# A change to a kernel

A Trainium2 kernel in raw Bass. Each change is traced through the code before it is run; then its result is given, and at the end why.

## The inputs

From the reference program:

~~~python
kernel_name = 'mk_flamingo_gated_d4_seqx_r4_73cd3e'
~~~

The reference program's inputs, by name, type and shape:

~~~text
x: float32 [16, 128, 256]
ctx_1024: float32 [16, 128, 256]
mask_BxSxS2_ik1: int32 [16, 128, 128]
g_xattn: float32 [4]
g_ffn: float32 [4]
L0_ffn_norm1_w: float32 [256]
L0_ffn_Wq: float32 [256, 256]
L0_ffn_Wk: float32 [256, 64]
L0_ffn_Wv: float32 [256, 64]
L0_ffn_Wo: float32 [256, 256]
L0_ffn_norm2_w: float32 [256]
L0_ffn_router_w: float32 [256, 8]
L0_ffn_router_b: float32 [8]
L0_ffn_W1: float32 [8, 256, 1024]
L0_ffn_b1: float32 [8, 1024]
L0_ffn_W2: float32 [8, 256, 1024]
L0_ffn_b2: float32 [8, 1024]
L0_ffn_W3: float32 [8, 1024, 256]
L0_ffn_b3: float32 [8, 256]
L1_xattn_Wq: float32 [256, 256]
L1_xattn_bq: float32 [256]
L1_xattn_Wk: float32 [256, 256]
L1_xattn_bk: float32 [256]
L1_xattn_Wv: float32 [256, 256]
L1_xattn_bv: float32 [256]
L1_xattn_Wo: float32 [256, 256]
L1_xattn_bo: float32 [256]
L1_ffn_sg_w: float32 [512, 256]
L1_ffn_su_w: float32 [512, 256]
L1_ffn_sd_w: float32 [256, 512]
L1_ffn_router_w: float32 [8, 256]
L1_ffn_routing_bias: float32 [8]
L1_ffn_wg: float32 [8, 512, 256]
L1_ffn_wu: float32 [8, 512, 256]
L1_ffn_wd: float32 [8, 256, 512]
L2_xattn_w_sim: float32 [768]
L2_xattn_b_sim: float32 [1]
L2_xattn_W_qv: float32 [1024, 256]
L2_xattn_b_qv: float32 [256]
L2_ffn_clip_x: float32 [1]
L2_ffn_clip_down: float32 [1]
L2_ffn_w_gate: float32 [704, 256]
L2_ffn_w_up: float32 [704, 256]
L2_ffn_w_down: float32 [256, 704]
L3_xattn_gamma: float32 [256]
L3_xattn_beta: float32 [256]
L3_ffn_Wg: float32 [4, 256]
L3_ffn_bg: float32 [4]
L3_ffn_Wi: float32 [1024, 256]
L3_ffn_Wo: float32 [256, 1024]
L3_ffn_A: float32 [4, 4, 256]
L3_ffn_B: float32 [4, 1024, 4]
~~~

## The kernel

This version passes the check below. Parts that the changes do not touch are left out, as marked.

~~~python
from contextlib import ExitStack
import numpy as np
import concourse.bass as bass
from concourse import mybir
ALU = mybir.AluOpType
ACT = mybir.ActivationFunctionType
AX = mybir.AxisListType.X
F32 = mybir.dt.float32
BF16 = mybir.dt.bfloat16
F32R = mybir.dt.float32r
I32 = mybir.dt.int32
U32 = mybir.dt.uint32
B, S, D = 16, 128, 256
P = 128
# ... lines 15 to 23 left out
BANK = 512
# ... lines 25 to 28 left out
C_IDENT, C_DECAY, C_COS, C_SIN, C_CAUSAL, C_LESS, C_HEAD, C_IOTA, C_END = (
    0, 128, 256, 384, 512, 640, 768, 776, 792)
def shape_constants():
# ... lines 32 to 43 left out
    c[:, C_LESS:C_LESS + P] = t[:, None] < t[None, :]
# ... lines 45 to 55 left out
def build(nc, I, out):
    top = ExitStack()
    names = {}
    layer_sems = []
    def sb_in(ctx, name, shape, dt=F32):
        return ctx.enter_context(nc.sbuf_tensor(name, shape, dt))
    def sem(name):
        names[name] = names.get(name, 0) + 1
        assert names[name] == 1, name
        handle = nc.alloc_semaphore(name=name)
        layer_sems.append(handle)
        return handle
    def end_layer():
        nc.clear_and_free_semaphores(list(layer_sems))
        nc.all_engine_barrier()
        layer_sems.clear()
    with top:
        X = sb_in(top, "X", [P, B, D])
        Z = sb_in(top, "Z", [P, B, D])
        CONST = sb_in(top, "CONST", [P, C_END])
        IDB = sb_in(top, "IDB", [P, P], BF16)
        GATES = sb_in(top, "GATES", [P, 8])
        STATS = sb_in(top, "STATS", [P, B, 6])
        MV = sb_in(top, "MV", [P, B, 2])
        RSTD = sb_in(top, "RSTD", [P, B])
        SMALL = sb_in(top, "SMALL", [P, 4, B])
        PS = top.enter_context(nc.psum_tensor("PS", [P, NB, BANK], F32))
        TOKENS = nc.dram_tensor("rows_by_token", (T, D), F32, kind="Internal").ap()
        YT = nc.dram_tensor("results_by_choice", (2 * T + ROUTED * SLOTS, D), F32, kind="Internal").ap()
        ZT = None
        def new_zt(ctx):
            nonlocal ZT
            names["ZT"] = names.get("ZT", 0) + 1
            ZT = sb_in(ctx, f"ZT{names['ZT']}", [P, KD, T])
        IDENT = CONST[:, C_IDENT:C_IDENT + P]
        RND = sb_in(top, "RND", [P, 1])
        s_const = sem("const_loaded")
        s_ctx, s_ctxT = (nc.alloc_semaphore(name=n) for n in ("ctx_loaded", "ctxT_loaded"))
        context = ExitStack()
        CTX = sb_in(context, "CTX", [P, B, D])
        CTXT = sb_in(context, "CTXT", [P, KD, T])
        def stats(b, src):
            return nc.vector.bn_stats(STATS[:, b, :], src[:, b, :])
        def load():
            PARTS = 4
            s_x = [sem(f"x_loaded{n}") for n in range(PARTS)]
            s_xs, s_gate = sem("x_stats"), sem("gates_done")
            part = lambda n: slice(n * B // PARTS, (n + 1) * B // PARTS)
            with nc.Block() as block:
                @block.sync
                def _(sp):
                    for n in range(PARTS):
                        sp.dma_start(X[:, part(n), :], I["x"][part(n)].rearrange("b s d -> s b d")).then_inc(s_x[n], 16)
                    sp.dma_start(CONST[:, :], I["consts"]).then_inc(s_const, 16)
                    for i, g in enumerate(("g_xattn", "g_ffn")):
                        sp.dma_start(GATES[:, 4 * i:4 * i + 4], I[g + "_rows"]).then_inc(s_const, 16)
                    sp.dma_start(CTX[:, :, :], I["ctx_1024"].rearrange("b s d -> s b d")).then_inc(s_ctx, 16)
                    sp.dma_start(CTXT[:, :, :], I["ctx_T"].rearrange("(k p) t -> p k t", p=P)).then_inc(s_ctxT, 16)
                @block.scalar
                def _(act):
                    act.wait_ge(s_const, 48)
                    nc.scalar.activation(GATES[:, :], GATES[:, :], ACT.Tanh).then_inc(s_gate, 1)
                @block.vector
                def _(dve):
                    for n in range(PARTS):
                        dve.wait_ge(s_x[n], 16)
                        for b in range(B)[part(n)]:
                            stats(b, X).then_inc(s_xs, 1)
                    dve.wait_ge(s_const, 48)
                    nc.vector.tensor_copy(IDB[:, :], IDENT).then_inc(s_gate, 1)
        def pair_bank(i, dt):
            v = PS[:, i, :]
            if dt == BF16:
                v = v.bitcast(BF16)[:, 0:BANK]
            return v.rearrange("p (k b s) -> p k b s", k=KD, b=2)
        def pair_target(dst, i):
            return dst[:, :, 2 * i * S:(2 * i + 2) * S].rearrange("p k (b s) -> p k b s", b=2)
        def turn_pair(i, src, ident):
            for k in range(KD):
                for j in range(2):
# ... lines 136 to 141 stand in the diff
                sem(f"{tag}_{n}") for n in ("stats", "var", "sd", "rstd", "z_dve", "z_act", "turned",
                                            "zt_dve", "zt_act", "loaded"))
            HB = B // 2
            half = lambda h: slice(h * HB, (h + 1) * HB)
            with nc.Block() as block:
                @block.sync
                def _(sp):
                    for dst, array in loads:
                        sp.dma_start(dst, array).then_inc(s_ld, 16)
                    if loads:
                        sp.wait_ge(s_ld, 16 * len(loads))
# ... lines 153 to 159 stand in the diff
                @block.vector
                def _(dve):
                    c = Chain(dve, s_stats)
                    def variance(h):
                        if not have_stats:
                            for b in range(h * HB, (h + 1) * HB):
                                c.step(stats(b, src))
                        at = c.n - HB
                        for n, b in enumerate(range(h * HB, (h + 1) * HB)):
                            if not have_stats:
                                dve.wait_ge(s_stats, at + n + 1)
                            c.step(nc.vector.bn_aggr(MV[:, b, :], STATS[:, b, :]))
                        c.wait()
                        nc.vector.tensor_scalar(SMALL[:, 0, half(h)], MV[:, half(h), 1], LN_EPS, None,
                                                ALU.add).then_inc(s_var, 1)
                    def rstd(h):
                        dve.wait_ge(s_sd, h + 1)
                        c.step(nc.vector.reciprocal(RSTD[:, half(h)], SMALL[:, 1, half(h)]))
                        c.wait()
                        nc.vector.scalar_tensor_tensor(out=SMALL[:, 2, half(h)], in0=MV[:, half(h), 0], scalar=-1.0,
                                                       in1=RSTD[:, half(h)], op0=ALU.mult,
                                                       op1=ALU.mult).then_inc(s_ok, 1)
                    def normalise(h):
                        for b in range(h * HB, (h + 1) * HB, 2):
                            nc.vector.tensor_scalar(Z[:, b, :], src[:, b, :], MV[:, b, 0:1], RSTD[:, b:b + 1],
                                                    ALU.subtract, ALU.mult).then_inc(s_zd, 1)
                    def out(h):
                        if turned:
                            for i in range(h * HB // 2, (h + 1) * HB // 2, 2):
                                dve.wait_ge(s_tr, i + 1)
                                nc.vector.tensor_copy(pair_target(ZT, i), pair_bank(i, F32)).then_inc(s_td, 1)
                    variance(0)
                    if have_stats:
                        variance(1)
                    rstd(0)
                    normalise(0)
                    if not have_stats:
                        variance(1)
                    rstd(1)
                    normalise(1)
                    out(0)
                    if rms:
                        c.step(nc.vector.tensor_tensor(SMALL[:, 0, :], MV[:, :, 1], RSTD[:, :], ALU.mult))
                        c.wait()
                        c.step(nc.vector.tensor_tensor(SMALL[:, 0, :], SMALL[:, 0, :], RSTD[:, :], ALU.mult))
                        c.wait()
                        nc.vector.tensor_scalar(SMALL[:, 0, :], SMALL[:, 0, :], RMS_EPS, None,
                                                ALU.add).then_inc(s_var, 1)
                        dve.wait_ge(s_sd, 3)
                        nc.vector.reciprocal(SMALL[:, 3, :], SMALL[:, 1, :]).then_inc(s_ok, 1)
                    out(1)
                @block.scalar
                def _(act):
                    def deviation(h):
                        act.wait_ge(s_var, h + 1)
                        nc.scalar.activation(SMALL[:, 1, half(h)], SMALL[:, 0, half(h)], ACT.Sqrt).then_inc(s_sd, 1)
                    def normalise(h):
                        act.wait_ge(s_ok, h + 1)
                        for b in range(h * HB + 1, (h + 1) * HB, 2):
                            nc.scalar.activation(Z[:, b, :], src[:, b, :], ACT.Identity, bias=SMALL[:, 2, b:b + 1],
                                                 scale=RSTD[:, b:b + 1]).then_inc(s_za, 1)
                    def out(h):
                        if turned:
                            for i in range(h * HB // 2 + 1, (h + 1) * HB // 2, 2):
                                act.wait_ge(s_tr, i + 1)
                                nc.scalar.copy(pair_target(ZT, i), pair_bank(i, F32)).then_inc(s_ta, 1)
                    deviation(0)
                    if have_stats:
                        deviation(1)
                    normalise(0)
                    if not have_stats:
                        deviation(1)
                    normalise(1)
                    if rms:
                        act.wait_ge(s_var, 3)
                        nc.scalar.activation(SMALL[:, 1, :], SMALL[:, 0, :], ACT.Sqrt).then_inc(s_sd, 1)
                    out(0)
                    out(1)
        def transpose_all(tag, src, dst, ident=None, loads=()):
            s_tr, s_even, s_odd, s_ld = (sem(f"{tag}_{n}") for n in ("turned", "out_dve", "out_act", "loaded"))
# ... lines 240 to 262 left out
        def project(tag, W, sources, jobs_of, ones=None, loads=(), combine=None):
            BLOCKS = T // BANK
# ... lines 265 to 269 left out
            with nc.Block() as block:
# ... lines 271 to 277 left out
                def _(pe):
                    if loads:
                        pe.wait_ge(s_ld, 16 * len(loads))
                    for j, (n, (src, at, cols, r, eng, _)) in enumerate(jobs):
                        if j >= NB:
                            pe.wait_ge(s_dve if jobs[j - NB][1][4] == "dve" else s_act, emptied(j - NB))
                        for k in range(KD):
                            if r is None:
                                ins = nc.tensor.matmul(PS[:, j % NB, :], W[:, k, at:at + cols],
                                                       sources[src][:, k, n * BANK:(n + 1) * BANK],
                                                       start=(k == 0), stop=(k == KD - 1))
                            else:
                                tok = n * BANK + r * S
# ... lines 291 to 323 left out
        def cols_job(src, at, dst, c, n, bias=None):
            def empty(bank):
                target = dst[:, c, n * BANK:(n + 1) * BANK]
# ... lines 327 to 330 left out
        def values_job(src, at, V, heads, n, r, bias=None):
            def empty(bank):
                target = V[:, n * (BANK // S) + r, :, 0:DH]
# ... lines 334 to 338 left out
        def decay_layer():
            with ExitStack() as c:
# ... lines 341 to 343 left out
                with nc.Block() as block:
# ... lines 345 to 351 left out
                    def _(pe):
                        for j in range(B // 2):
                            pe.wait_ge(s_sq, j + 1)
                            nc.tensor.matmul(PS[:, j, :], CONST[:, C_DECAY:C_DECAY + P], SQ[:, 2 * j:2 * j + 2, :],
# ... lines 356 to 379 left out
        def attention_core(tag, QT, KT, V, AO, groups, causal):
            with ExitStack() as c:
                ER, PR, KR = 4, 2, 3
                KBD = sb_in(c, f"{tag}_KBD", [P, KR, 4, P])
                E = sb_in(c, f"{tag}_E", [P, ER, 2 * BANK])
                PT = sb_in(c, f"{tag}_PT", [P, PR, 2 * BANK])
# ... lines 386 to 388 left out
                OS = sb_in(c, f"{tag}_OS", [P, BANK])
# ... lines 390 to 398 left out
                with nc.Block() as block:
                    @block.gpsimd
                    def _(pool):
                        for h in range(STEPS):
# ... lines 403 to 405 left out
                            nc.gpsimd.tensor_tensor(
# ... lines 407 to 409 left out
                                CONST[:, C_HEAD:C_HEAD + 4].rearrange("p (h o) -> p h o", o=1)
# ... lines 411 to 413 left out
                    def _(pe):
                        if causal:
                            pe.wait_ge(s_cm, 1)
                        def scores(h):
# ... lines 418 to 421 left out
                            if causal:
                                for half in range(2):
                                    nc.tensor.matmul(bank(h, half), IDB[:, :], CM[:, :, :], start=True, stop=False)
# ... lines 425 to 469 left out
                    def _(dve):
                        nc.vector.memset(OT, 0.0).then_inc(s_clear, 1)
                        if causal:
                            nc.vector.tensor_copy(
                                CM[:, :, :], CONST[:, C_CAUSAL:C_CAUSAL + P].rearrange("p (o s) -> p o s", o=1)
# ... lines 475 to 526 left out
        def l0_attention():
            layernorm("l0a_ln", rms=True, have_stats=True)
            with ExitStack() as c:
                new_zt(c)
                AO = sb_in(c, "l0a_AO", [P, B, D])
                with ExitStack() as c2:
# ... lines 533 to 535 left out
                    with ExitStack() as c3:
                        W = sb_in(c3, "l0a_W", [P, KD, 2 * D + NG * DH])
                        XR = AO
                        with ExitStack() as c4:
# ... lines 540 to 546 left out
                            with nc.Block() as block:
# ... lines 548 to 557 left out
                                HB = B // 2
                                half = lambda h: slice(h * HB, (h + 1) * HB)
                                parity = lambda h, par: (ZS[:, half(h), :]
                                                         .rearrange("p b (i two) -> p b two i", two=2)[:, :, par, :])
                                table = lambda n: (CS[:, n, :].rearrange("p (o i) -> p o i", o=1)
                                                   .broadcast_to([P, HB, P]))
                                @block.vector
                                def _(dve):
                                    dve.wait_ge(s_n, 16)
                                    we = N1[:, :].rearrange("p (i two) -> p two i", two=2)
                                    for n, (tab, par) in enumerate(((C_COS, 0), (C_SIN, 1), (C_SIN, 0), (C_COS, 1))):
                                        nc.vector.tensor_tensor(CS[:, n, :], CONST[:, tab:tab + P], we[:, par, :],
# ... lines 570 to 574 left out
                                    def products(h):
                                        dve.wait_ge(s_za, (h + 1) * HB // 2)
                                        dve.wait_ge(s_zs, (h + 1) * HB // 2)
# ... lines 578 to 602 left out
                                def _(pool):
                                    pool.wait_ge(s_cs, 4)
                                    for h in range(2):
                                        pool.wait_ge(s_za, (h + 1) * HB // 2)
                                        pool.wait_ge(s_zs, (h + 1) * HB // 2)
# ... lines 608 to 614 left out
                        project("l0a_qkv", W[:, :, :], [ZT], lambda n: (
                            [cols_job(0, 0, QT, k, n) for k in range(KD)]
                            + [cols_job(0, D, KT, k, n) for k in range(KD)]
                            + [values_job(0, 2 * D, V, NG, n, r) for r in range(BANK // S)]), ones=V[:, :, :, DH])
# ... lines 619 to 669 left out
        class KeysValues:
# ... lines 671 to 678 left out
            def pe(self, pe, lo, hi):
                for u in range(lo, hi):
# ... lines 681 to 683 left out
                    for k in range(KD):
                        if what == "k":
                            block, c = n // KD, n % KD
                            ins = nc.tensor.matmul(self.bank(u), l1["WKV"][:, k, c * P:(c + 1) * P],
                                                   CTXT[:, k, block * BANK:(block + 1) * BANK],
# ... lines 689 to 693 left out
            def act(self, act, lo, hi):
                for u in range(lo, hi):
                    what, n = self.UNITS[u]
                    act.wait_ge(self.s_full, u - self.lo + 1)
                    if what == "k":
                        block, c = n // KD, n % KD
                        ins = nc.scalar.activation(l1["KT"][:, c, block * BANK:(block + 1) * BANK], self.bank(u),
# ... lines 701 to 707 left out
        def l1_queries(QT, WO, BO):
            GR, GB = 4, 4
            with ExitStack() as c:
# ... lines 711 to 720 left out
                with nc.Block() as block:
# ... lines 722 to 771 left out
                    def _(act):
# ... lines 773 to 785 left out
                        def queries(g):
                            for k in range(KD):
                                act.wait_ge(s_q, KD * g + k + 1)
                                nc.scalar.activation(QT[:, k, g * BANK:(g + 1) * BANK], qb(k), ACT.Identity,
# ... lines 790 to 799 left out
                    def _(pe):
                        kv.pe(pe, kv.lo, kv.hi)
                        kv.end(pe)
                        for g in range(GR):
# ... lines 804 to 815 left out
                            for k in range(KD):
                                if g >= 1:
                                    pe.wait_ge(s_qt, KD * (g - 1) + k + 1)
                                for j in range(KD):
                                    ins = nc.tensor.matmul(qb(k), WQ[:, j, k * P:(k + 1) * P],
                                                           ZT[:, j, g * BANK:(g + 1) * BANK],
# ... lines 822 to 879 left out
        def top_two(s_chain_name, c, dve, SRC, M8, IX, IXF, OH, experts):
# ... lines 881 to 888 left out
            iota = CONST[:, C_IOTA:C_IOTA + experts].rearrange("p (o e) -> p o e", o=1).broadcast_to([P, B, experts])
# ... lines 890 to 894 left out
        def route(tag, RW, bias_rows, gating, gate, W12, ROWS, TAB, TE, expert_tiles, weights, fill=None):
            E8 = 8
            with ExitStack() as c:
# ... lines 898 to 935 left out
                with nc.Block() as block:
                    @block.tensor
                    def _(pe):
# ... lines 939 to 946 left out
                        nc.tensor.matmul(rank, CONST[:, C_LESS:C_LESS + P], A[:, :, :],
# ... lines 948 to 1459 left out
                        for j in range(3):
                            gather_from(0, j)
                            pool.wait_ge(s_from, j + 1)
                            gather(j)
                        turns(pool, tile)
                        pool.wait_ge(s_to, tiles)
                        pool.wait_ge(s_ycopy, tiles)
                        put(LAST[1])
                        for par in range(2):
                            pool.wait_ge(s_store[par], 16 * R * ((tiles + 1 - par) // 2))
        class Combine:
            RING = 8
            def __init__(self, c, tag, W12):
                self.W12 = W12
                self.GA = sb_in(c, f"{tag}_GA", [P, self.RING, 2, D])
                self.s_g = [sem(f"{tag}_gathered{r}") for r in range(self.RING)]
                self.s_used, self.s_st = (sem(f"{tag}_{n}") for n in ("used", "stats"))
            def load(self, sp):
                by_block = YT[0:2 * T, :].rearrange("(k b p) d -> b p k d", k=2, p=P)
                for b in range(B):
                    if b >= self.RING:
                        sp.wait_ge(self.s_used, 2 * (b - self.RING + 1))
                    sp.dma_start(self.GA[:, b % self.RING, :, :], by_block[b]).then_inc(self.s_g[b % self.RING], 16)
            def x_stats(self, dve, b):
                dve.wait_ge(self.s_used, 2 * b + 2)
                stats(b, X).then_inc(self.s_st, 1)
            def sequence(self, dve, b):
                for k in range(2):
                    if k:
                        dve.wait_ge(self.s_used, 2 * b + 1)
                    else:
                        dve.wait_ge(self.s_g[b % self.RING], 16 * (b // self.RING + 1))
                    nc.vector.scalar_tensor_tensor(out=X[:, b, :], in0=self.GA[:, b % self.RING, k, :],
                                                   scalar=self.W12[:, k, b:b + 1], in1=X[:, b, :],
                                                   op0=ALU.mult, op1=ALU.add).then_inc(self.s_used, 1)
                    if k == 0 and b >= 1:
                        self.x_stats(dve, b - 1)
            def end(self, dve):
                self.x_stats(dve, B - 1)
        def l0_moe():
            c = carried
            W12 = sb_in(c, "l0m_W12", [P, 2, B])
            TAB = SlotTables(c, "l0m")
            l1_tiles()
            l1["W12"] = W12
            kv = KeysValues("l1a_kv", 0, KeysValues.BEHIND)
            with ExitStack() as c1:
                TE = sb_in(c1, "l0m_TE", [P, ROUTED], I32)
                weights = ExpertWeights(c1, "l0m_e", 1024, I["l0_up"], I["l0_down"], TE,
                                        (I["l0_b12"], I["l0_b3_rows"]))
                with ExitStack() as c2:
                    new_zt(c2)
                    XN = sb_in(c2, "l0m_XN", [P, B, D])
                    N2 = sb_in(c2, "l0m_N2", [P, D])
                    RW = sb_in(c2, "l0m_RW", [P, KD, 8])
                    RB = sb_in(c2, "l0m_RB", [P, 8])
                    s_w, s_st, s_sd, s_n, s_tr, s_zt, s_one, s_kv = (
                        sem(f"l0m_{n}") for n in ("w", "steps", "sd", "normed", "turned", "zt", "ones", "kv_loaded"))
                    with nc.Block() as block:
                        @block.sync
                        def _(sp):
                            sp.dma_start(N2[:, :], I["norm2_rows"]).then_inc(s_w, 16)
                            sp.dma_start(RB[:, :], I["l0_rb_rows"]).then_inc(s_w, 16)
                            sp.dma_start(RW[:, :, :],
                                         I["L0_ffn_router_w"].rearrange("(k p) n -> p k n", p=P)).then_inc(s_w, 16)
                            for i, w in enumerate("kv"):
                                sp.dma_start(l1["WKV"][:, :, i * D:(i + 1) * D],
                                             I[f"l1_w{w}_t"].rearrange("(k p) n -> p k n", p=P)).then_inc(s_kv, 16)
                            sp.dma_start(l1["BC"][:, :, :], I["l1_bias_cols"]).then_inc(s_kv, 16)
                            sp.wait_ge(s_w, 48)
                            sp.wait_ge(s_kv, 48)
                        @block.gpsimd
                        def _(pool):
                            nc.gpsimd.memset(l1["V"][:, :, :, DH], 1.0).then_inc(s_one, 1)
                        @block.scalar
                        def _(act):
                            act.wait_ge(s_st, 1)
                            nc.scalar.activation(SMALL[:, 2, :], SMALL[:, 1, :], ACT.Sqrt).then_inc(s_sd, 1)
                            for i in range(B // 2):
                                act.wait_ge(s_tr, i + 1)
# ... lines 1540 to 1546 stand in the diff
                        def _(dve):
                            nc.vector.tensor_scalar(SMALL[:, 1, :], SMALL[:, 0, :], 1.0 / D, RMS_EPS,
                                                    ALU.mult, ALU.add).then_inc(s_st, 1)
                            dve.wait_ge(s_sd, 1)
                            nc.vector.reciprocal(SMALL[:, 3, :], SMALL[:, 2, :]).then_inc(s_st, 1)
                            dve.wait_ge(s_st, 2)
                            dve.wait_ge(s_w, 48)
                            for b in range(B):
                                nc.vector.scalar_tensor_tensor(out=XN[:, b, :], in0=Z[:, b, :],
                                                               scalar=SMALL[:, 3, b:b + 1], in1=N2[:, :],
                                                               op0=ALU.mult, op1=ALU.mult).then_inc(s_n, 1)
                    route("l0m_r", RW, RB[:, :], "softmax", 4, W12, XN, TAB, TE, ROUTED, weights, kv)
                expert_tiles("l0m_e", weights, TAB, kv, Z.rearrange("p b d -> p (b d)"))
        def l1_moe():
            with ExitStack() as c:
                W12 = sb_in(c, "l1m_W12", [P, 2, B])
                TAB = SlotTables(c, "l1m")
                TE = sb_in(c, "l1m_TE", [P, ROUTED], I32)
                new_zt(c)
                shared = SharedExpert(c, "l1m_sh", 512, 5)
                with ExitStack() as c1:
                    weights = ExpertWeights(c1, "l1m_e", 512, I["l1_up"], I["l1_down"], TE, None)
                    with ExitStack() as c2:
                        RW = sb_in(c2, "l1m_RW", [P, KD, 8])
                        RB = sb_in(c2, "l1m_RB", [P, 8])
                        SU = sb_in(c2, "l1m_SU", [P, KD, 2, 512])
                        SD = sb_in(c2, "l1m_SD", [P, 4, D])
                        layernorm("l1m_ln", have_stats=True, turned=True, loads=[
                            (RB[:, :], I["l1_rb_rows"]),
                            (RW[:, :, :], I["l1_rw_t"].rearrange("(k p) n -> p k n", p=P)),
                            (SU[:, :, :, :], I["l1_shared_up"]), (SD[:, :, :], I["l1_shared_down"])])
                        route("l1m_r", RW, RB[:, :], "sigmoid", 5, W12, Z, TAB, TE, ROUTED, weights)
                        shared.run("l1m_sh1", 0, B // 2, split=(SU, SD))
                    expert_tiles("l1m_e", weights, TAB)
                combine = Combine(c, "l1m_c", W12)
                shared.run("l1m_sh2", B // 2, B, on_sp=combine.load, combine=combine)
        class SharedExpert:
            def __init__(self, c, tag, FF, gate):
                self.FF, self.gate = FF, gate
                self.UH, self.UL = (sb_in(c, f"{tag}_U{n}", [P, KD, 2, FF], F32R) for n in "HL")
                self.DH, self.DL = (sb_in(c, f"{tag}_D{n}", [P, FF // P, D], F32R) for n in "HL")
            def run(self, tag, lo, hi, split=None, on_sp=None, combine=None):
                UH, UL, DH, DL = self.UH, self.UL, self.DH, self.DL
                NF, TOK = self.FF // P, 256
                R = TOK // P
                BLOCKS = (hi - lo) // R
                with ExitStack() as c:
                    CH = sb_in(c, f"{tag}_CH", [P, 2, KD, TOK], F32R)
                    CL = sb_in(c, f"{tag}_CL", [P, 2, KD, TOK], F32R)
                    SG = sb_in(c, f"{tag}_SG", [P, 2, TOK])
                    HR = sb_in(c, f"{tag}_HR", [P, 2, TOK])
                    HH = sb_in(c, f"{tag}_HH", [P, 2, NF, TOK], F32R)
                    HL = sb_in(c, f"{tag}_HL", [P, 2, NF, TOK], F32R)
                    s_wh, s_wl, s_ch, s_cl, s_up, s_silu, s_hr, s_hh, s_hl, s_y, s_out = (
                        sem(f"{tag}_{n}") for n in ("weights_high", "weights_low", "cols_high", "cols_low",
                                                    "up_done", "silu", "hidden", "hidden_high", "hidden_low",
                                                    "down_done", "out"))
                    units = [(n, f) for n in range(BLOCKS) for f in range(NF)]
                    cols = lambda n: ZT[:, :, lo * S + n * TOK:lo * S + (n + 1) * TOK]
                    hb = lambda u, a: PS[:, 2 * (u % 3) + a, 0:TOK]
                    yb = lambda b: PS[:, 6 + b % 2, 0:D]
                    with nc.Block() as block:
                        @block.sync
                        def _(sp):
                            if on_sp is not None:
                                on_sp(sp)
                        @block.tensor
                        def _(pe):
                            def down(n):
                                for r in range(R):
                                    b = n * R + r
                                    if r == 0:
                                        pe.wait_ge(s_hh, NF * (n + 1))
                                        pe.wait_ge(s_hl, NF * (n + 1))
                                        if split:
                                            pe.wait_ge(s_wh, KD + 1)
                                            pe.wait_ge(s_wl, KD + 1)
                                    if b >= 2:
                                        pe.wait_ge(s_out, b - 1)
                                    passes = [(h, w, f) for f in range(NF) for h, w in ((HH, DH), (HH, DL), (HL, DH))]
# ... lines 1627 to 1814 left out
        def l2_attention():
# ... lines 1816 to 1818 left out
            with ExitStack() as c:
# ... lines 1820 to 1856 left out
                with nc.Block() as block:
# ... lines 1858 to 1864 left out
                    def _(pe):
# ... lines 1866 to 1912 left out
                        def turn_batt(g):
                            pe.wait_ge(s_bs, g + 1)
                            nc.tensor.transpose(small[:, 0:GROUP], BT[:, g % 2, :],
                                                CONST[0:GROUP, C_IDENT:C_IDENT + GROUP]).then_inc(s_bt, 1)
# ... lines 1917 to 2158 left out
        def l2_ffn():
# ... lines 2160 to 2162 left out
            with ExitStack() as c:
# ... lines 2164 to 2176 left out
                with ExitStack() as c2:
# ... lines 2178 to 2229 left out
                    transpose_all("l2f_z", ZQ, ZQT, ident=IDB[:, :])
                    s_t, s_ev, s_dg, s_sd, s_fs = (sem(f"l2f_{n}") for n in ("w_turned", "w_copied", "diag", "sd", "fs"))
                    DG = TMPQ[:, 0, 0:D].rearrange("p (k d) -> p k d", k=KD)
                    with nc.Block() as block:
# ... lines 2234 to 2236 left out
                        def _(pe):
                            for a in range(2):
                                for k in range(KD):
                                    for n in range(NC6):
                                        ins = nc.tensor.transpose(bank16(2 * a + k)[:, n * P:(n + 1) * P],
                                                                  WRQ[:, a * NC6 + n, k * P:(k + 1) * P], IDB[:, :])
                                    ins.then_inc(s_t, 1)
                            for k in range(KD):
                                for n in range(NC6):
                                    m = rows_of(n)
                                    ins = nc.tensor.transpose(bank16(4 + k)[0:m, n * P:(n + 1) * P],
                                                              WDQ[:, k, n * P:n * P + m], IDB[:, :])
# ... lines 2249 to 2253 left out
                        def _(dve):
                            nc.vector.tensor_tensor(
                                DG, CONST[:, C_IDENT:C_IDENT + P].rearrange("p (o d) -> p o d", o=1).broadcast_to([P, KD, P]),
# ... lines 2257 to 2276 left out
                SG = sb_in(c, "l2f_SG", [P, 2, BANK])
                HM = sb_in(c, "l2f_HM", [P, NC6 * (T // BANK)])
                s_g, s_s, s_h, s_m, s_0 = (sem(f"l2f_{n}") for n in ("up", "silu", "hidden", "largest", "cleared"))
                units = [(n, ch) for n in range(T // BANK) for ch in range(NC6)]
                with nc.Block() as block:
                    @block.tensor
                    def _(pe):
                        for u, (n, ch) in enumerate(units):
# ... lines 2285 to 2287 left out
                            for a in range(2):
                                for k in range(KD):
                                    ins = nc.tensor.matmul(PS[0:m, 2 * (u % 4) + a, :], UPT[:, k, a, ch * P:ch * P + m],
                                                           ZQT[:, k, n * BANK:(n + 1) * BANK],
# ... lines 2292 to 2302 left out
                    def largest(u, dve):
# ... lines 2304 to 2306 left out
                        nc.vector.tensor_reduce(HM[0:m, u:u + 1], H[0:m, ch, n * BANK:(n + 1) * BANK], AX, ALU.max,
                                                apply_absolute_value=True).then_inc(s_m, 1)
                    @block.vector
                    def _(dve):
                        nc.vector.memset(HM[:, :], 0.0).then_inc(s_0, 1)
                        dve.wait_ge(s_0, 1)
                        for u, (n, ch) in enumerate(units):
                            m = rows_of(ch)
                            dve.wait_ge(s_s, u + 1)
                            cols = slice(n * BANK, (n + 1) * BANK)
# ... lines 2317 to 2362 left out
        def l3_attention():
            HEAD, PARTS = 4, 4
            PB = B // PARTS
            with ExitStack() as c:
# ... lines 2367 to 2389 left out
                with nc.Block() as block:
# ... lines 2391 to 2397 left out
                    def _(pe):
# ... lines 2399 to 2405 left out
                        def scores(b):
# ... lines 2407 to 2410 left out
                            nc.tensor.matmul(sbank(b), IDB[:, :], NG[:, b, :], start=True, stop=False)
# ... lines 2412 to 2545 left out
        def l3_ffn():
            FF, E4, RK = 1024, 4, 4
            NF = FF // P
            NBK, R = T // BANK, BANK // P
            FIRST = R
            RING, HELD = 6, 4
            RS = 2 * 32 + E4 * RK
            NG3 = E4 + E4 * RK
            with ExitStack() as c:
# ... lines 2555 to 2577 left out
                CH, CL = (sb_in(c, f"l3f_C{n}", [P, 2, KD, BANK], F32R) for n in "HL")
                HH, HL = (sb_in(c, f"l3f_H{n}", [P, RING, BANK], F32R) for n in "HL")
                HA = lambda u: WI.rearrange("p k f -> p (k f)")[:, (u % HELD) * BANK:(u % HELD + 1) * BANK]
                WB = sb_in(c, "l3f_WB", [P, T])
                zrow = Z.rearrange("p b d -> p (b d)")
                HB = lambda u: zrow[:, (u % HELD) * BANK:(u % HELD + 1) * BANK]
                HR = lambda u: zrow[:, (HELD + u % HELD) * BANK:(HELD + u % HELD + 1) * BANK]
# ... lines 2585 to 2604 left out
                with nc.Block() as block:
# ... lines 2606 to 2618 left out
                    def _(pe):
# ... lines 2620 to 2651 left out
                        def first(u):
# ... lines 2653 to 2665 left out
                            nc.tensor.matmul(PS[:, u % 4, :], BMS[:, f * P:(f + 1) * P],
                                             LT[:, 0, n * BANK:(n + 1) * BANK],
                                             start=False, stop=True, skip_group_check=True).then_inc(s_p1, 1)
                        def second(u):
                            n, f = units[u]
                            pe.wait_ge(s_h1, u + 1)
                            nc.tensor.matmul(PS[:, u % 4, :], BMS[:, f * P:(f + 1) * P],
                                             LT[:, 1, n * BANK:(n + 1) * BANK], start=False, stop=True,
# ... lines 2674 to 2717 left out
                    def _(act):
# ... lines 2719 to 2731 left out
                        def cols_high(n):
# ... lines 2733 to 2736 left out
                            nc.scalar.copy(CH[:, n % 2, :, :], ZT[:, :, n * BANK:(n + 1) * BANK]).then_inc(s_ch, 1)
                        def copy_piece(q):
                            n, what = q // 3, q % 3
                            act.wait_ge(s_pc, q + 1)
                            cols = slice(n * BANK, (n + 1) * BANK)
# ... lines 2742 to 2791 left out
                    def _(pool):
# ... lines 2793 to 2810 left out
                        for u in range(N):
# ... lines 2812 to 2815 left out
                            nc.gpsimd.tensor_tensor(HR(u), HA(u), HB(u), ALU.add).then_inc(s_h, 1)
# ... lines 2817 to 2819 left out
                    def _(dve):
# ... lines 2821 to 2856 left out
                        def choose(g):
# ... lines 2858 to 2862 left out
                            iota = CONST[:, C_IOTA:C_IOTA + E4].rearrange("p (o e) -> p o e", o=1).broadcast_to([P, nb, E4])
# ... lines 2864 to 2889 left out
                        def cols_low(n):
                            dve.wait_ge(s_ch, n + 1)
                            nc.vector.tensor_tensor(CL[:, n % 2, :, :], ZT[:, :, n * BANK:(n + 1) * BANK],
                                                    CH[:, n % 2, :, :].bitcast(F32), ALU.subtract).then_inc(s_cl, 1)
                        def read(u):
# ... lines 2895 to 2900 left out
                            nc.vector.scalar_tensor_tensor(out=HB(u), in0=PS[:, u % 4, :], scalar=0.0,
                                                           in1=WB[:, n * BANK:(n + 1) * BANK],
# ... lines 2903 to 2995 left out
        e, _, _, ff = w.shape
        return w.reshape(e, KD, P, 2, ff).transpose(0, 2, 1, 3, 4)
    def down(w):
        e, ff, _ = w.shape
# ... lines 3000 to 3044 left out
~~~

## The check

Each version is built for the chip and then run in the instruction-level simulator with its race detector on. The run must end, and the outputs must be finite and agree with the reference within bounds. A version can fail by a data race, a semaphore race, a deadlock, NaN or inf, wrong values, a read of memory that it has not written, or a refusal by the build. The simulator fills memory that was never written with NaN and refuses most reads of bytes that still belong to an earlier tile.

## Change 1, to the kernel above

~~~diff
--- before.py
+++ after.py
@@ -136,6 +136,9 @@
                     ins = nc.tensor.transpose(pair_bank(i, src.dtype)[:, k, j, :],
                                               src[:, 2 * i + j, k * P:(k + 1) * P], ident)
             return ins
+        def keep_busy(n):
+            for _ in range(n):
+                nc.tensor.matmul(PS[:, B // 2 - 1, :], IDB[:, :], CONST[:, 0:BANK // 2].bitcast(BF16), start=True, stop=True)
         def layernorm(tag, rms=False, src=None, have_stats=False, turned=False, loads=()):
             src = X if src is None else src
             s_stats, s_var, s_sd, s_ok, s_zd, s_za, s_tr, s_td, s_ta, s_ld = (
@@ -153,7 +156,10 @@
                 @block.tensor
                 def _(pe):
                     if turned:
+                        keep_busy(12)
                         for i in range(HB):
+                            if i < HB - 1:
+                                keep_busy(2)
                             pe.wait_ge(s_zd, i + 1)
                             pe.wait_ge(s_za, i + 1)
                             turn_pair(i, Z, IDENT).then_inc(s_tr, 1)
@@ -1540,7 +1546,10 @@
                                 nc.scalar.copy(pair_target(ZT, i), pair_bank(i, F32)).then_inc(s_zt, 1)
                         @block.tensor
                         def _(pe):
+                            keep_busy(8)
                             for i in range(B // 2):
+                                if i < B // 2 - 1:
+                                    keep_busy(2)
                                 pe.wait_ge(s_n, 2 * i + 2)
                                 turn_pair(i, XN, IDENT).then_inc(s_tr, 1)
                         @block.vector
~~~

### Trace

1. Hunk 1 adds `keep_busy(n)`: n matmuls into `PS[:, B // 2 - 1, :]` = bank 7, all 512 columns, stationary `IDB[:, :]` (bf16 128×128), moving `CONST[:, 0:256].bitcast(BF16)` (512 bf16 columns), start and stop True, no semaphore. Hunk 2 calls `keep_busy(12)` and then `keep_busy(2)` for i = 0..6 in the tensor block of `layernorm` when `turned`. Hunk 3 calls `keep_busy(8)` and `keep_busy(2)` for i = 0..6 in the tensor block of `l0_moe`.

2. Operand legality. The moving operand is 256 fp32 columns reread as 512 bf16, matching 512 fp32 output columns, exactly one 2 KiB bank. Stationary is bf16 128 by 128; both operands are bf16 and start at partition 0. `CONST` has C_END = 792 columns, so 0:256 is inside. The shape fits.

3. Who writes the operands before the read? `load()` fills `CONST` by DMA with `s_const`, and `IDB` by `nc.vector.tensor_copy(IDB[:, :], IDENT).then_inc(s_gate, 1)`. Does anything order these before the matmuls? In `load()` the vector engine waits `s_const` 48 before the copy. The new matmuls wait on nothing. The printed `turned` call is `layernorm("l1m_ln", have_stats=True, turned=True, ...)`, and `l0_moe` is layer 0. Both come after `l0_attention`, whose Blocks lie between. `pe.wait_ge(s_cm, 1)` followed by the `IDB` matmul shows PE reading `IDB` in causal attention after a DVE increment issued later than the copy. `end_layer` also has `nc.all_engine_barrier()`. The copy and the loads are therefore long complete when either changed block starts.

4. Values: columns 0:128 are the identity and 128:256 the decay table, whose fp32 words are read as bf16 halves. Could a low half be a NaN pattern? Identity words 1.0 and 0.0 give halves 0x3f80 and 0. A decay entry's low mantissa half can be any 16 bits; an exponent field of all ones, 0x7f80..0x7fff or 0xff80..0xffff, would need low bits 7..14 all set, about one value in 256 for arbitrary mantissas. The lines that build the decay table are left out. Such a NaN would land only in bank 7, and matter only if read or flagged on the way.

5. Who reads bank 7? In `layernorm`, `turn_pair(7)` writes `pair_bank(7, F32)`, whose 2×2×128 = 512 columns cover the whole bank. Each transpose covers a 128-column slot and overwrites it. Trip i = 0: twelve plus two dummies to bank 7, then pair 0 to bank 0. Trip 6: two dummies to bank 7, pair 6 to bank 6. Trip 7: `i < HB - 1` is false, so no dummy; the pair goes to bank 7 and `s_tr` becomes 8. HB = 8, so the guard stops exactly at the owner trip. matmuls complete in program order and PSUM writes land in issue order, as the Trainium skill's PSUM page says, so transposes replace all dummy data.

6. Can an evacuating engine collide on bank 7? Activation's `out` for odd i waits `s_tr, i + 1`; for bank 7 that is 8, reached only after the last transpose. DVE takes even i, banks 0, 2, 4, 6. The s_tr increment rides on the transpose, which completes after all earlier PE matmuls. No reader meets a dummy write.

7. In `l0_moe`, activation copies pair i after `act.wait_ge(s_tr, i + 1)`; i = 7 waits for 8. Dummies stop at i = 6 under `i < B // 2 - 1`. The same ordering holds.

8. Is bank 7 still in use by an earlier phase when the first dummies issue? Originally `turn_pair(7)` waited for `s_zd`/`s_za`; the dummies wait for nothing. Each phase is its own `nc.Block()`, and preceding code relies on block exits to separate reuse: for instance, `layernorm`'s Z writes and SMALL reuse wait on no semaphore from the preceding block, and `turn_pair(0)` writes bank 0 with no wait on earlier bank readers. In `l0_moe`, `SMALL[:, 0, :]` is read by DVE at once without a wait. The l0_moe DVE block writes only SBUF, and no engine but PE touches bank 7 inside either block before `s_tr` 8.

9. Does anything write `CONST[:, 0:256]` or `IDB` inside these blocks? `layernorm` loads go to RB, RW, SU, SD; `l0_moe` loads to N2, RB, RW, WKV and BC. None overlaps. Reads of `IDENT` beside PE reads are harmless.

10. Accumulation: each dummy has start and stop True, so no group stays open. Later transposes clear bits and nothing accumulates. No semaphore count changes, so waits keep their values and no cycle arises.

11. Weighing: the riskiest new access is the unwaited write to bank 7, closed by the guard before trip 7, in-order PE writes, and the `s_tr` 8 wait. The remaining doubt is a NaN pattern in decay halves, confined to an overwritten bank. The forecast is a pass.

Verdict before the run: it passes the check (chance of passing: 85 in 100).

### Result

The version produced NaN or inf.

~~~text
NonfiniteError: CONST has 155 nan elements, 0.23651123046875%
~~~

## Trying a fix

Step 4 found it: 155 of the 128 × 512 = 65536 bf16 values in `CONST[:, 0:BANK // 2].bitcast(BF16)` are NaN, the stated 0.2365 percent, likely decay halves. The check rejects the operand itself, so the moving data must be finite as bf16, as the identity words are.

~~~diff
--- before.py
+++ after.py
@@ -138,6 +138,8 @@
             return ins
         def keep_busy(n):
-            for _ in range(n):
-                nc.tensor.matmul(PS[:, B // 2 - 1, :], IDB[:, :], CONST[:, 0:BANK // 2].bitcast(BF16), start=True, stop=True)
+            for q in range(2 * n):
+                at = (q % 2) * 2 * P
+                nc.tensor.matmul(PS[:, B // 2 - 1, at:at + 2 * P], IDB[:, :],
+                                 CONST[:, C_IDENT:C_IDENT + P].bitcast(BF16), start=True, stop=True)
         def layernorm(tag, rms=False, src=None, have_stats=False, turned=False, loads=()):
             src = X if src is None else src
~~~

The identity's fp32 words split into 0x3f80 and 0, so all 256 moving columns are finite. Two matmuls now cover the two halves of bank 7, streaming the same 512 columns per former dummy. Each opens and closes its own group, and the final transposes still overwrite the bank before `s_tr` reaches 8. No memory or semaphore count changes. The remaining risk is an earlier user of bank 7 in lines left out. Chance of passing: 91 in 100.

The patched version passed the check.

The run confirms that the filler matmuls pass with a finite moving operand and bank 7 written in halves; the patched version was not run on a chip. The patch cures the fault and keeps every filler call and its place, at the price of two instructions for each former one. "streaming the same 512 columns" holds for the count only: the same 256 identity columns are read twice. No other printed line bitcasts `CONST`.

## Why change 1 failed

The deciding rule comes from the check, which lists "NaN or inf" among the failures, and from the message, which names an operand and not an output. Before the change, the PE in these two blocks read only `Z` or `XN` and `IDENT`, each in its own dtype.

On a chip the NaNs would reach only bank 7, where the pair-7 transposes land later in issue order; the Trainium skill's PSUM page says a `first_mm` write overwrites data. Likely no harm there; not run.

The trace in hindsight. Step 4 holds. It reached the mechanism and closed with "matter only if read or flagged on the way", but did not follow that condition up. The matmul itself reads the operand, so the condition is met, and the check fails on that. Step 4's own rate over 128 × 128 decay words gives about 64 if all were arbitrary, far from zero. Step 11 is the step that went wrong: it called this a remaining doubt "confined to an overwritten bank", treating the output as the only thing checked, and forecast a pass. The printed `.bitcast(BF16)` on a slice that spans `C_DECAY` at 128:256 was enough to see the risk; the lines that build the decay table are left out, so the count itself could not be read off.

Steps 5 to 8, on order and the guard before trip 7, answer a question about PSUM contents, not about the operand. The patched version keeps that order and passed.

To carry over. When an instruction reads fp32 data bitcast to bf16, check whether low mantissa halves can form NaN or inf patterns; an overwritten result does not excuse a NaN operand under a check that covers operands as well as outputs.
